# A change to a kernel

A Trainium2 kernel in raw Bass. Each change is traced through the code before it is run; then its result is given, and at the end why.

## The reference

~~~python
import numpy as np
import jax
import jax.numpy as jnp
def _softmax(x, axis=-1):
    return jax.nn.softmax(x, axis=axis)
def _gelu(x):
    return jax.nn.gelu(x, approximate=True)
def _silu(x):
    return jax.nn.silu(x)
def _sigmoid(x):
    return jax.nn.sigmoid(x)
def _layernorm(x, axis=-1, eps=1e-05):
    m = jnp.mean(x, axis=axis, keepdims=True)
    v = jnp.var(x, axis=axis, keepdims=True)
    return (x - m) / jnp.sqrt(v + eps)
def _scatter_add(tgt, idx, src, axis=0):
    return tgt.at[idx].add(src)
def _segment_sum(src, seg, n):
    return jax.ops.segment_sum(src, seg, n)
kernel_name = 'mk_xattn_ffn_d1_seqx_r8_694b48'
def setup_inputs(seed: int=0):
    np.random.seed(seed)
    _w = jnp.asarray
    def _rec_inputs():
        import jax
        import jax.numpy as jnp
        _rk = jax.random.key(seed)
        x = -0.0002928 + 1 * jax.random.normal(jax.random.fold_in(_rk, 1), (8, 256, 128), jnp.float32)
        _lenS = 256 - jax.random.randint(jax.random.fold_in(_rk, 7), (8,), 0, max(1, 256 // 4) + 1, jnp.int32)
        _lenS2 = 512 - jax.random.randint(jax.random.fold_in(_rk, 8), (8,), 0, max(1, 512 // 4) + 1, jnp.int32)
        _ctx_2048P = jax.random.normal(jax.random.fold_in(_rk, 11), (8, 16, 256), jnp.float32)
        _ctx_2048c = jax.random.dirichlet(jax.random.fold_in(_rk, 511), 0.3 * jnp.ones((16,), jnp.float32), (8, 512))
        _ctx_2048t = jnp.einsum('bsk,bkd->bsd', _ctx_2048c, _ctx_2048P)
        _ctx_2048t = _ctx_2048t * jax.lax.rsqrt(jnp.mean(jnp.square(_ctx_2048t)) + 1e-12) * 0.953939
        ctx_2048 = -0.000514642 + 1.00011 * (_ctx_2048t + 0.3 * jax.random.normal(jax.random.fold_in(_rk, 611), (8, 512, 256), jnp.float32))
        return (x, ctx_2048)
    x, ctx_2048 = _rec_inputs()
    def _L0_xattn_setup():
        import jax, jax.numpy as jnp
        import numpy as np
        NUM_HEADS = 16
        key = jax.random.key(seed)
        ks = jax.random.split(key, 5)
        dim = 128
        B, N, N_c = (4, 128, 32)
        x = jax.random.normal(ks[0], (B, N, dim), dtype=jnp.float32)
        context = jax.random.normal(ks[1], (B, N_c, 2 * dim), dtype=jnp.float32)
        w_qkv = jax.random.normal(ks[2], (3 * dim, dim), dtype=jnp.float32) * 0.02
        w_proj = jax.random.normal(ks[3], (dim, dim), dtype=jnp.float32) * 0.02
        b_proj = jax.random.normal(ks[4], (dim,), dtype=jnp.float32) * 0.02
        return {'x': x, 'context': context, 'w_qkv': w_qkv, 'w_proj': w_proj, 'b_proj': b_proj}
    _L0_xattn_all = _L0_xattn_setup()
    _L0_xattn_in = {k: v for k, v in _L0_xattn_all.items() if k in ('w_qkv', 'w_proj', 'b_proj')}
    del _L0_xattn_all
    def _L0_ffn_setup():
        import jax, jax.numpy as jnp
        import numpy as np
        E, K = (8, 2)
        key = jax.random.key(seed)
        ks = jax.random.split(key, 5)
        B, S, H, I = (2, 128, 128, 512)
        scale_h = 1.0 / np.sqrt(H)
        scale_i = 1.0 / np.sqrt(I)
        return {'hidden_states': jax.random.normal(ks[0], (B, S, H), jnp.float32), 'conf_w': jax.random.normal(ks[1], (E, H), jnp.float32) * 0.1 * scale_h, 'conf_b': jnp.zeros((E,), jnp.float32), 'gate_w': jax.random.normal(ks[2], (E, I, H), jnp.float32) * scale_h, 'up_w': jax.random.normal(ks[3], (E, I, H), jnp.float32) * scale_h, 'down_w': jax.random.normal(ks[4], (E, H, I), jnp.float32) * scale_i, 'wealth': jnp.ones((E,), jnp.float32)}
    _L0_ffn_all = _L0_ffn_setup()
    _L0_ffn_in = {k: v for k, v in _L0_ffn_all.items() if k in ('conf_w', 'conf_b', 'gate_w', 'up_w', 'down_w', 'wealth')}
    del _L0_ffn_all
    return {'x': x, 'ctx_2048': ctx_2048, 'L0_xattn_w_qkv': _L0_xattn_in['w_qkv'], 'L0_xattn_w_proj': _L0_xattn_in['w_proj'], 'L0_xattn_b_proj': _L0_xattn_in['b_proj'], 'L0_ffn_conf_w': _L0_ffn_in['conf_w'], 'L0_ffn_conf_b': _L0_ffn_in['conf_b'], 'L0_ffn_gate_w': _L0_ffn_in['gate_w'], 'L0_ffn_up_w': _L0_ffn_in['up_w'], 'L0_ffn_down_w': _L0_ffn_in['down_w'], 'L0_ffn_wealth': _L0_ffn_in['wealth']}
def reference(x, ctx_2048, L0_xattn_w_qkv, L0_xattn_w_proj, L0_xattn_b_proj, L0_ffn_conf_w, L0_ffn_conf_b, L0_ffn_gate_w, L0_ffn_up_w, L0_ffn_down_w, L0_ffn_wealth):
    import jax
    import jax.numpy as jnp
    def _L0_xattn_ref(x, context, w_qkv, w_proj, b_proj):
        import jax, jax.numpy as jnp
        import numpy as np
        NUM_HEADS = 16
        B, N, C = x.shape
        H = NUM_HEADS
        D = C // H
        scale = D ** (-0.5)
        qkv = (x @ w_qkv.T).reshape(B, N, 3, H, D).transpose(2, 0, 3, 1, 4)
        q, k, v = (qkv[0], qkv[1], qkv[2])
        N_c = context.shape[1]
        kv = context.reshape(B, N_c, 2, H, D).transpose(2, 0, 3, 1, 4)
        extra_k, extra_v = (kv[0], kv[1])
        k = jnp.concatenate([extra_k, k], axis=2)
        v = jnp.concatenate([extra_v, v], axis=2)
        dtype = q.dtype
        attn = jnp.einsum('bhnd,bhmd->bhnm', q * scale, k).astype(jnp.float32)
        attn = jax.nn.softmax(attn, axis=-1).astype(dtype)
        out = jnp.einsum('bhnm,bhmd->bhnd', attn, v)
        out = out.transpose(0, 2, 1, 3).reshape(B, N, C)
        return out @ w_proj.T + b_proj
    def _L0_ffn_ref(hidden_states, conf_w, conf_b, gate_w, up_w, down_w, wealth):
        import jax, jax.numpy as jnp
        import numpy as np
        E, K = (8, 2)
        x = hidden_states
        confidences = jax.nn.sigmoid(jnp.einsum('bsh,eh->bse', x, conf_w) + conf_b)
        bids = confidences * wealth
        top_bids, selected_experts = jax.lax.top_k(bids, K)
        sorted_bids = -jnp.sort(-bids, axis=-1)
        payments = jnp.broadcast_to(sorted_bids[..., K:K + 1], top_bids.shape)
        routing_weights = jax.nn.softmax(top_bids, axis=-1)
        combine = jnp.sum(jax.nn.one_hot(selected_experts, E, dtype=x.dtype) * routing_weights[..., None], axis=2)
        def ffn(gw, uw, dw):
            g = jnp.einsum('bsh,ih->bsi', x, gw)
            u = jnp.einsum('bsh,ih->bsi', x, uw)
            return jnp.einsum('bsi,hi->bsh', jax.nn.silu(g) * u, dw)
        expert_out = jax.vmap(ffn)(gate_w, up_w, down_w)
        output = jnp.einsum('ebsh,bse->bsh', expert_out, combine)
        return output
    x = x + _L0_xattn_ref(_layernorm(x, axis=-1), ctx_2048, L0_xattn_w_qkv, L0_xattn_w_proj, L0_xattn_b_proj)
    x = x + _L0_ffn_ref(_layernorm(x, axis=-1), L0_ffn_conf_w, L0_ffn_conf_b, L0_ffn_gate_w, L0_ffn_up_w, L0_ffn_down_w, L0_ffn_wealth)
    return x
_drawn_inputs = setup_inputs
def setup_inputs(seed=0):
    import zlib
    import numpy as np
    out = dict(_drawn_inputs(seed))
    spreads = {'L0_ffn_conf_b': (0.0, 0.1), 'L0_ffn_wealth': (1.0, 0.2)}
    factors = {'L0_xattn_w_qkv': 5.619}
    for name, (base, spread) in spreads.items():
        noise = np.random.default_rng([zlib.crc32(name.encode()), seed]).standard_normal(out[name].shape)
        drawn = base * np.exp(spread * noise) if base else spread * noise
        out[name] = jnp.asarray(drawn.astype(out[name].dtype))
    for name, factor in factors.items():
        out[name] = (out[name] * factor).astype(out[name].dtype)
    return out
~~~

## The kernel

This version passes the check below. Parts that the changes do not touch are left out, as marked.

~~~python
from contextlib import ExitStack
import numpy as np
import concourse.bass as bass
from concourse import mybir
F32 = mybir.dt.float32
F32R = mybir.dt.float32r
I32 = mybir.dt.int32
ALU = mybir.AluOpType
ACT = mybir.ActivationFunctionType
AX = mybir.AxisListType
P = 128
B, N, C = 8, 256, 128
NC_ = 512
HEADS, D = 16, 8
QT = N // P
CT = NC_ // P
KT = CT + QT
KEYS = KT * P
TILES = B * QT
G = 4
T = HEADS // G
QUADS = B * T
ROWS = 32
SCALE = float(D) ** -0.5
EPS = 1e-5
E, I = 8, 512
IC = I // P
BANK = 512
def wait_for(engine, sem, value):
    if not isinstance(value, int) or value > 0:
        engine.wait_ge(sem, value)
def layernorm(vec, act, src, dst, stats, aggr, rstd, done):
    stats_in, aggr_in, std_in, rstd_in, norm_out = done
    def vector_stats():
        for i in range(TILES):
            vec.bn_stats(stats[:, i, :], src[:, i, :])\
               .then_inc(stats_in, 1)
        for i in range(TILES):
            vec.wait_ge(stats_in, i + 1)
            vec.bn_aggr(aggr[:, i, :], stats[:, i, :]).then_inc(aggr_in, 1)
    def scalar_std(eps):
        act.wait_ge(aggr_in, TILES)
        act.activation(rstd[:, 0, :], aggr[:, :, 1], ACT.Sqrt, bias=eps, scale=1.0).then_inc(std_in, 1)
    def vector_norm(i, first=False):
        if first:
            vec.wait_ge(std_in, 1)
            vec.reciprocal(rstd[:, 1, :], rstd[:, 0, :]).then_inc(rstd_in, 1)
            vec.wait_ge(rstd_in, 1)
        vec.tensor_scalar(dst[:, i, :], src[:, i, :], aggr[:, i, 0:1], rstd[:, 1, i:i + 1],
                          ALU.subtract, ALU.mult).then_inc(norm_out, 1)
    return vector_stats, scalar_std, vector_norm
XUNITS = 2 * KT
MUNITS = G + G // 2
GROUPS = 6
OWN = NC_
RING = 3
PAIR = G // 2
TILE = P // 2
STEP = 4
MAX_ROW = 3
def attend(nc, m, d):
    with ExitStack() as ctx:
        sem = lambda name: ctx.enter_context(nc.semaphore(name))
        sb = lambda name, shape, dt=F32: ctx.enter_context(nc.sbuf_tensor(name, shape, dt))
        psum = lambda name, banks=1: ctx.enter_context(nc.psum_tensor(name, [P, banks * BANK], F32))
# ... lines 66 to 69 left out
        values_const, maxes_const = sem("values_const"), sem("maxes_const")
# ... lines 71 to 74 left out
        ctx_split, own_split, own_first = sem("ctx_split"), sem("own_split"), sem("own_first")
        bias_added = sem("bias_added")
        rows_in, max_in = [sem(f"rows_in{t}") for t in range(T)], [sem(f"max_in{t}") for t in range(T)]
# ... lines 78 to 94 left out
        masked = sb("masked", [P, 2, 2, PAIR, N])
# ... lines 96 to 98 left out
        value_cols = sb("value_cols", [P, T, KT, G, ROWS])
# ... lines 100 to 106 left out
        pv_ps = psum("pv_ps")
        parts_f, keys_f, blocks_f, maxT_f = [a[:].bitcast(F32) for a in (parts, keys, blocks, maxT)]
        FIRST = 2 * QT
        block = ctx.enter_context(nc.Block())
        def steps(step):
            for s in range(-2, QUADS + 2):
                step(s, *divmod(s, T))
        has_scores = lambda s: 0 <= s < QUADS
        turns = [("xT", 0), ("kq", 0), ("v", 0), ("xT", 1)]
        for s in range(-2, QUADS + 2):
            b, r = divmod(s, T)
            later = 0 <= b < B - 2
            turns += [("exp", s * XUNITS + u) for u in range(4) if has_scores(s)]
            turns += [("max", s + 1)] if has_scores(s + 1) else []
            turns += [("proj", b - 1)] if r == 1 and b >= 1 else [("kq", b + 2)] if r == 2 and b + 2 < B else []
            turns += [("exp", s * XUNITS + u) for u in range(4, 8) if has_scores(s)]
            turns += [("out", s - 1)] if 1 <= s <= QUADS else []
            turns += [("exp", s * XUNITS + u) for u in range(8, XUNITS) if has_scores(s)]
            turns += [("attnT", b - 1)] if r == 0 and b >= 1 else [("xT", b + 2)] if r == 1 and later else \
                [("v", b + 2)] if r == 2 and b + 2 < B else []
        turn = {unit: n for n, unit in enumerate(turns)}
        taken = {"exp": (exp_done, 1), "max": (maxT_copied, 1), "out": (out_done, 1), "attnT": (attnT_copied, 1),
                 "proj": (proj_done, 1), "xT": (xt_copied, 1), "kq": (kq_copied, 2), "v": (v_copied, 1)}
        def bank(kind, index):
            return ring_ps[turn[kind, index] % RING]
        def free_bank(pe, kind, index):
            n = turn[kind, index]
            if n >= RING:
                before, count = turns[n - RING]
                sem, parts_each = taken[before]
                pe.wait_ge(sem, parts_each * (count + 1))
            return ring_ps[n % RING]
        def load_keysT(engine, c):
            engine.dma_start(raw[:, c % 2, 0:NC_], d["ctx_kT"][c]).then_inc(keysT_in[c % 2], 16)
        def spread_blocks(engine, q):
            c, t = divmod(q, T)
            for j, part in enumerate((0, 0, 1)):
                engine.dma_start(blocks_f[j::STEP, t], masked[ROWS * t:ROWS * (t + 1), c % 2, part])\
                      .then_inc(rows_in[t], 16)
        def mask_queries(engine, c, part):
            spread = [P, PAIR, N]
            return engine.tensor_tensor(masked[:, c % 2, part],
                                        parts_f[:, c % 2, part, KEYS:KEYS + N].unsqueeze(1).to_broadcast(spread),
                                        mask[:].unsqueeze(2).to_broadcast(spread), ALU.mult)
        rows_spread = lambda q: 16 * (6 + 7 * (q // T))
        @block.sync
        def _(sp):
            def load_values(c):
                sp.dma_start(ctx_v[:, c % 2], d["ctx_v"][c].rearrange("(t p) f -> p t f", p=P)).then_inc(values_in[c % 2], 16)
            def spread_rows(q):
                c, t = divmod(q, T)
                high, rest = parts_f[:, c % 2, 0], parts_f[:, c % 2, 1]
                head = slice(ROWS * t, ROWS * (t + 1))
                for j, part in enumerate((high, rest, high)):
                    sp.dma_start(keys_f[j::STEP, t, :], part[head, 0:KEYS]).then_inc(rows_in[t], 16)
                if q:
                    spread_blocks(sp, q)
                if c:
                    sp.dma_start(blocks_f[MAX_ROW::ROWS, t], blocks_f[MAX_ROW + STEP::ROWS, t])\
                      .then_inc(rows_in[t], 16)
            x_view = d["x"].rearrange("b (t p) c -> p (b t) c", p=P)
            sp.dma_start(m.x[:, 0:FIRST, :], x_view[:, 0:FIRST, :]).then_inc(x_in[0], 16)
            sp.dma_start(wqkv[:], d["w_qkvT"]).then_inc(w_in, 16)
            sp.dma_start(m.x[:, FIRST:, :], x_view[:, FIRST:, :]).then_inc(x_in[1], 16)
            load_keysT(sp, 1)
            load_values(0)
            sp.dma_start(bias[:], d["b_proj"].rearrange("(a c) -> a c", a=1).to_broadcast([P, C])).then_inc(bias_in, 16)
            sp.dma_start(wproj[:], d["w_projT"]).then_inc(proj_in, 16)
            load_values(1)
            sp.wait_ge(blocks_zero, T)
            sp.wait_ge(rows_const, 1)
            sp.wait_ge(ctx_split, 2)
            sp.wait_ge(own_first, 2)
            spread_rows(0)
            sp.wait_ge(own_first, 4)
            for q in range(1, T):
                spread_rows(q)
            def step(s, b, r):
                if r == 0 and 0 <= b < B - 2:
                    sp.wait_ge(ctx_split, 2 * b + 2)
                    load_keysT(sp, b + 2)
                if r == 1 and 0 <= b < B - 2:
                    sp.wait_ge(values_ready, 2 * T * (b + 1))
                    load_values(b + 2)
                if has_scores(s + 1):
                    sp.wait_ge(maxT_copied, s + 2)
                    q = (s + 1) % T
                    sp.dma_start(blocks_f[MAX_ROW::ROWS, q], maxT_f[:, (s + 1) % 2, :]).then_inc(max_in[q], 16)
                if 4 <= s < 4 + 2 * E:
                    e, (w, src) = (s - 4) % E, ((m.gate, "gateT"), (m.up, "upT"))[(s - 4) // E]
                    sp.dma_start(w[:, e, :], d[src][e]).then_inc(m.gate_up_in, 16)
                if has_scores(s) and s + T < QUADS:
                    c = (s + T) // T
                    sp.wait_ge(ctx_split, 2 * c + 2)
                    sp.wait_ge(own_split, 4 * c)
                    sp.wait_ge(exp_filled, (s + 1) * XUNITS)
                    spread_rows(s + T)
            steps(step)
        @block.gpsimd
        def _(pool):
            heads = lambda ap: ap.rearrange("p k (g d) -> p k g d", d=D)
            def split(done, before, c, cols):
                pool.tensor_copy(parts[:, c % 2, 0, cols], raw[:, c % 2, cols]).then_inc(done, 1)
                pool.wait_ge(done, before + 1)
                pool.tensor_tensor(parts[:, c % 2, 1, cols], raw[:, c % 2, cols], parts[:, c % 2, 0, cols], ALU.subtract)\
                    .then_inc(done, 1)
            def split_context(c):
                pool.wait_ge(keysT_in[c % 2], 16 * (c // 2 + 1))
                if c >= 2:
                    for t in range(T):
                        pool.wait_ge(rows_in[t], rows_spread(T * (c - 2)))
                split(ctx_split, 2 * c, c, slice(0, NC_))
            def split_own(c):
                pool.wait_ge(kq_copied, 2 * c + 2)
                split(own_split, 4 * c - 4, c, slice(OWN, OWN + 2 * N))
                for part in range(2):
                    pool.wait_ge(own_split, 4 * c - 3 + part)
                    mask_queries(pool, c, part).then_inc(own_split, 1)
            def fill_values(q):
                c, t = divmod(q, T)
                cols = slice(G * D * t, G * D * (t + 1))
                if t == 0:
                    pool.wait_ge(values_in[c % 2], 16 * (c // 2 + 1))
                    pool.wait_ge(v_copied, c + 1)
                pool.tensor_copy(value_cols[:, t, 0:CT, :, 0:D], heads(ctx_v[:, c % 2, :, cols])).then_inc(values_ready, 1)
                pool.tensor_copy(value_cols[:, t, CT:KT, :, 0:D], heads(own_v[:, c % 2, :, cols])).then_inc(values_ready, 1)
            def add_bias(c):
                pool.wait_ge(norm_out, QT * (c + 1))
                tiles = m.x[:, QT * c:QT * (c + 1), :]
                pool.tensor_tensor(tiles, tiles, bias[:].unsqueeze(1).to_broadcast([P, QT, C]), ALU.add)\
                    .then_inc(bias_added, 1)
            pool.memset(m.eps[:], EPS).then_inc(const_done, 1)
            pool.memset(m.ident[:], 0.0).then_inc(ident_zero, 1)
            pool.wait_ge(ident_zero, 1)
            pool.affine_select(out=m.ident[:], in_=m.ident[:], compare_op=ALU.not_equal, fill=1.0, base=0,
                               pattern=[[-1, P]], channel_multiplier=1).then_inc(ident_done, 1)
            for t in range(T):
                pool.memset(blocks[:, t].bitcast(F32), 0.0).then_inc(blocks_zero, 1)
            split_context(0)
            pool.wait_ge(ident_done, 1)
            pool.tensor_copy(ident_r[:], m.ident[:]).then_inc(ident_done, 1)
            pool.memset(maxes[:].bitcast(F32), 0.0).then_inc(maxes_const, 1)
            pool.memset(m.ones[:], 1.0)
            pool.memset(value_cols[:, :, :, :, D:D + 1], 1.0).then_inc(values_const, 1)
            pool.memset(value_cols[:, :, :, :, D + 1:ROWS], 0.0).then_inc(values_const, 1)
            split_context(1)
            for q in range(3):
                fill_values(q)
            pool.wait_ge(bias_in, 16)
            pool.wait_ge(mask_ready, 2)
            def step(s, b, r):
                if has_scores(s + 1):
                    par, q = (s + 1) % 2, s + 1
                    slots = maxes[:, par, :, 0:2 * G].rearrange("p q (a h g) -> p a h g q", a=2, h=2)
                    all_max = rowmax[:, par].rearrange("p (a g) q -> p a g q", a=2)
                    pool.wait_ge(rowmax_ready, q + 1)
                    if q == 0:
                        pool.wait_ge(maxes_const, 1)
                    if q >= 2:
                        pool.wait_ge(maxT_filled, q - 1)
                    pool.tensor_copy(slots[:, :, 0], all_max).then_inc(split_max, 1)
                    pool.wait_ge(split_max, 2 * q + 1)
                    pool.tensor_tensor(slots[:, :, 1], all_max, slots[:, :, 0], ALU.subtract).then_inc(split_max, 1)
                if 0 <= s and s + 3 < QUADS:
                    wait_for(pool, pv_filled, s)
                    fill_values(s + 3)
                if r == 3 and b == -1:
                    split_own(1)
                    add_bias(0)
                    add_bias(1)
                if 0 <= b < B - 2:
                    if r == 1:
                        add_bias(b + 2)
                    if r == 2:
                        split_context(b + 2)
                    if r == 3:
                        split_own(b + 2)
            steps(step)
        @block.scalar
        def _(act):
            def deviation(first, last, done):
                act.wait_ge(aggr_in, last)
                act.activation(rstd[:, 0, first:last], aggr[:, first:last, 1], ACT.Sqrt, bias=m.eps[:], scale=1.0)\
                   .then_inc(std_in, 1)
            def copy_xT(c):
                act.wait_ge(xt_filled, c + 1)
                wait_for(act, v_filled, c)
                act.activation(xnT[:], bank("xT", c)[:, 0:N], ACT.Copy).then_inc(xt_copied, 1)
            def copy_keys_queries(c):
                act.wait_ge(kq_filled, c + 1)
                if c == 2:
                    act.wait_ge(own_first, 2)
                if c > 2:
                    act.wait_ge(own_split, 4 * (c - 2))
                act.activation(raw[:, c % 2, OWN:OWN + N], bank("kq", c)[:, 0:N], ACT.Copy).then_inc(kq_copied, 1)
                act.activation(raw[:, c % 2, OWN + N:OWN + 2 * N], bank("kq", c)[:, N:2 * N], ACT.Copy, scale=SCALE)\
                   .then_inc(kq_copied, 1)
            def copy_values(c):
                act.wait_ge(v_filled, c + 1)
                if c >= 2:
                    act.wait_ge(values_ready, 2 * T * (c - 1))
                act.activation(own_v[:, c % 2], bank("v", c)[:, 0:QT * C].rearrange("p (q c) -> p q c", c=C), ACT.Copy)\
                   .then_inc(v_copied, 1)
            load_keysT(act, 0)
            act.wait_ge(const_done, 1)
            act.activation(warm[:, 0:1], m.eps[:], ACT.Sqrt)
            deviation(0, FIRST, 1)
            copy_xT(0)
            copy_keys_queries(0)
            copy_values(0)
            act.wait_ge(blocks_zero, T)
            act.wait_ge(own_first, 4)
            spread_blocks(act, 0)
            copy_xT(1)
            deviation(FIRST, TILES, 2)
            act.activation(warm[:, 1:2], m.eps[:], ACT.Exp)
            def step(s, b, r):
                par = s % 2
                for u in range(XUNITS):
                    if u == 4:
                        if 1 <= s <= QUADS:
                            act.wait_ge(pv_filled, s)
                            wait_for(act, out_filled, s - 1)
                            act.activation(pv_sb[:], pv_ps[:, 0:N], ACT.Copy).then_inc(pv_copied, 1)
                        if has_scores(s + 1):
                            act.wait_ge(maxT_filled, s + 2)
                            if s + 1 >= 2:
                                act.wait_ge(max_in[(s - 1) % T], 16 * ((s - 1) // T + 1))
                            act.activation(maxT[:, (s + 1) % 2, :], bank("max", s + 1)[0:2 * G, 0:N].bitcast(F32R), ACT.Copy)\
                               .then_inc(maxT_copied, 1)
                        if r == 2 and b + 2 < B:
                            copy_keys_queries(b + 2)
                    if has_scores(s):
                        if u == 0:
                            wait_for(act, pv_filled, s - 1)
                        k, a = divmod(u, 2)
                        act.wait_ge(exp_filled, s * XUNITS + u + 1)
                        act.activation(probs[par][:, k, PAIR * a:PAIR * (a + 1)],
                                       bank("exp", s * XUNITS + u)[:].rearrange("p (g n) -> p g n", n=N), ACT.Exp).then_inc(exp_done, 1)
                if r == 0 and b >= 1:
                    act.wait_ge(attnT_filled, b)
                    wait_for(act, proj_filled, b - 1)
                    act.activation(attnT[:], bank("attnT", b - 1)[:, 0:QT * P].rearrange("p (q n) -> p q n", n=P), ACT.Copy)\
                       .then_inc(attnT_copied, 1)
                if r == 1 and 0 <= b < B - 2:
                    copy_xT(b + 2)
                if r == 2 and b + 2 < B:
                    copy_values(b + 2)
            steps(step)
        @block.vector
        def _(vec):
            def statistics(first, last):
                for i in range(first, last):
                    vec.bn_stats(stats[:, i, :], m.x[:, i, :]).then_inc(stats_in, 1)
                for i in range(first, last):
                    vec.wait_ge(stats_in, i + 1)
                    vec.bn_aggr(aggr[:, i, :], stats[:, i, :]).then_inc(aggr_in, 1)
            def inverse(first, last, count):
                vec.wait_ge(std_in, count)
                vec.reciprocal(rstd[:, 1, first:last], rstd[:, 0, first:last]).then_inc(rstd_in, 1)
                vec.wait_ge(rstd_in, count)
            def normalize_x(c):
                for i in range(QT * c, QT * (c + 1)):
                    vec.tensor_scalar(xn[:, i, :], m.x[:, i, :], aggr[:, i, 0:1], rstd[:, 1, i:i + 1],
                                      ALU.subtract, ALU.mult).then_inc(norm_out, 1)
            def reduce_unit(q, w):
                par = q % 2
                vec.wait_ge(max_filled, q * MUNITS + w + 1)
                if w < G:
                    g, i = divmod(w, QT)
                    out, bank = max_part[:, par, 0, :, g, i], max_ps[w % 2][:].rearrange("p (a n) -> p a n", n=NC_)
                else:
                    out, bank = max_part[:, par, 1, :, w - G], max_ps[w % 2][:].rearrange("p (a q n) -> p a q n", a=2, n=N)
                vec.reduce_max(out, bank, axis=AX.X).then_inc(max_done, 1)
            def row_maxima(q):
                par = q % 2
                vec.wait_ge(max_done, q * MUNITS + MUNITS)
                wait_for(vec, split_max, 2 * (q - 1))
                merged = max_part[:, par].rearrange("p k a g q -> p k (a g) q")
                vec.tensor_tensor(rowmax[:, par], merged[:, 0], merged[:, 1], ALU.max)\
                   .then_inc(rowmax_ready, 1)
# ... lines 388 to 405 left out
            vec.wait_ge(ident_done, 1)
            vec.tensor_reduce(head_hot[:], m.ident[:].rearrange("p (h d) -> p h d", d=D), axis=AX.X, op=ALU.add)\
               .then_inc(mask_ready, 1)
            vec.wait_ge(mask_ready, 1)
            vec.tensor_reduce(mask[:], head_hot[:].rearrange("p (t g) -> p g t", g=PAIR), axis=AX.X, op=ALU.add)\
               .then_inc(mask_ready, 1)
            statistics(FIRST, FIRST + 4)
            vec.wait_ge(mask_ready, 2)
            own = slice(OWN, OWN + 2 * N)
            vec.wait_ge(kq_copied, 2)
            vec.tensor_copy(parts[:, 0, 0, own], raw[:, 0, own]).then_inc(own_first, 1)
            vec.wait_ge(own_first, 1)
            vec.tensor_tensor(parts[:, 0, 1, own], raw[:, 0, own], parts[:, 0, 0, own], ALU.subtract).then_inc(own_first, 1)
            for part in range(2):
                vec.wait_ge(own_first, part + 1)
                mask_queries(vec, 0, part).then_inc(own_first, 1)
            statistics(FIRST + 4, TILES)
            inverse(FIRST, TILES, 2)
            def step(s, b, r):
                for w in range(MUNITS):
                    if has_scores(s + 2):
                        reduce_unit(s + 2, w)
                    if w == 1 and r == 1 and b >= 1:
                        vec.wait_ge(proj_filled, b)
                        vec.wait_ge(bias_added, b)
                        tiles = m.x[:, QT * (b - 1):QT * b, :]
                        vec.tensor_tensor(tiles, bank("proj", b - 1)[:, 0:QT * C].rearrange("p (q c) -> p q c", c=C), tiles,
                                          ALU.add)\
                           .then_inc(proj_done, 1)
                    if w == 1 and r == 0 and 0 <= b < B - 2:
                        normalize_x(b + 2)
                    if w == 3 and 1 <= s <= QUADS:
                        normalize(s - 1)
                if has_scores(s + 2):
                    row_maxima(s + 2)
            steps(step)
        @block.tensor
        def _(pe):
            def transpose_x(c):
                pe.wait_ge(norm_out, QT * (c + 1))
                ps = free_bank(pe, "xT", c)
                for q in range(QT):
                    mm = pe.transpose(ps[:, q * P:(q + 1) * P], xn[:, QT * c + q, :], m.ident[:])
                mm.then_inc(xt_filled, 1)
            def project_keys_queries(c):
                pe.wait_ge(xt_copied, c + 1)
                ps = free_bank(pe, "kq", c)
                pe.matmul(ps[:, 0:N], wqkv[:, C:2 * C], xnT[:], start=True, stop=True)
                pe.matmul(ps[:, N:2 * N], wqkv[:, 0:C], xnT[:], start=True, stop=True).then_inc(kq_filled, 1)
            def project_values(c):
                ps = free_bank(pe, "v", c)
                for q in range(QT):
                    mm = pe.matmul(ps[:, q * C:(q + 1) * C], xnT[:, q * P:(q + 1) * P], wqkv[:, 2 * C:3 * C],
                                   start=True, stop=True)
                mm.then_inc(v_filled, 1)
            def max_half(q, w, a):
                t, rows = q % T, slice(TILE * a, TILE * (a + 1))
                if w == 0 and a:
                    pe.wait_ge(rows_in[t], rows_spread(q))
                if a:
                    wait_for(pe, max_done, q * MUNITS + w - 1)
# ... lines 467 to 477 left out
            def transpose_maxima(q):
                pe.wait_ge(split_max, 2 * q + 2)
                ps = free_bank(pe, "max", q)[:].bitcast(F32R)
                for i in range(QT):
                    mm = pe.transpose(ps[:, i * P:(i + 1) * P], maxes[:, q % 2, i, :], ident_r[:])
                mm.then_inc(maxT_filled, 1)
            def exp_unit(q, u):
                t, (k, a) = q % T, divmod(u, 2)
                rows = slice(TILE * a, TILE * (a + 1))
                if u == 0:
                    pe.wait_ge(max_in[t], 16 * (q // T + 1))
                ps = free_bank(pe, "exp", q * XUNITS + u)
                pe.matmul(ps[:], keys[rows, t, k * P:(k + 1) * P], blocks[rows, t], start=True, stop=True)\
                  .then_inc(exp_filled, 1)
            def pv_tile(q, k):
# ... lines 493 to 497 left out
                for g in range(G):
                    mm = pe.matmul(pv_ps[ROWS * g:ROWS * (g + 1), 0:N], value_cols[:, t, k, g, :],
                                   probs[q % 2][:, k, g, :], start=(k == 0), stop=(k == KT - 1))
                if k == KT - 1:
                    mm.then_inc(pv_filled, 1)
            def transpose_out(q):
                pe.wait_ge(pv_copied, q + 1)
                ps = free_bank(pe, "out", q)
                for i in range(QT):
                    mm = pe.transpose(ps[:, i * P:(i + 1) * P], pv_sb[:, i * P:(i + 1) * P], m.ident[:])
                mm.then_inc(out_filled, 1)
            def transpose_attention(b):
                pe.wait_ge(out_done, T * (b + 1))
                ps = free_bank(pe, "attnT", b)
                for i in range(QT):
                    mm = pe.transpose(ps[:, i * P:(i + 1) * P], attn[:, i, :], m.ident[:])
                mm.then_inc(attnT_filled, 1)
            def project_out(b):
                pe.wait_ge(attnT_copied, b + 1)
                ps = free_bank(pe, "proj", b)
                for i in range(QT):
                    mm = pe.matmul(ps[:, i * C:(i + 1) * C], attnT[:, i, :], wproj[:], start=True, stop=True)
                mm.then_inc(proj_filled, 1)
            pe.wait_ge(ident_done, 1)
            transpose_x(0)
            pe.wait_ge(w_in, 16)
            project_keys_queries(0)
            project_values(0)
            transpose_x(1)
            pe.wait_ge(ident_done, 2)
            pe.wait_ge(values_const, 2)
            pe.wait_ge(proj_in, 16)
            pe.wait_ge(rows_const, 1)
            def step(s, b, r):
                for i in range(GROUPS):
                    for a in range(2):
                        if has_scores(s + 2):
                            max_half(s + 2, i, 1 - a)
                        if has_scores(s):
                            exp_unit(s, 2 * i + a)
                    if i == 1:
                        if has_scores(s - 1):
                            for k in (4, 5):
                                pv_tile(s - 1, k)
                        if has_scores(s + 1):
                            transpose_maxima(s + 1)
                        if r == 1 and b >= 1:
                            project_out(b - 1)
                        if r == 2 and b + 2 < B:
                            project_keys_queries(b + 2)
                    if i in (3, 5) and has_scores(s):
                        for k in (i - 3, i - 2):
                            pv_tile(s, k)
                    if i == 3 and 1 <= s <= QUADS:
                        transpose_out(s - 1)
                    if i == 5:
                        if r == 0 and b >= 1:
                            transpose_attention(b - 1)
                        if r == 1 and 0 <= b < B - 2:
                            transpose_x(b + 2)
                        if r == 2 and b + 2 < B:
                            project_values(b + 2)
            steps(step)
class Memory:
    def __init__(self, nc, ctx):
        sb = lambda name, shape, dt=F32: ctx.enter_context(nc.sbuf_tensor(name, shape, dt))
        self.x = sb("x", [P, TILES, C])
        self.gate, self.up = sb("gate", [P, E, I]), sb("up", [P, E, I])
        self.ones = sb("ones", [P, P])
        self.eps = sb("eps_sb", [P, 1])
        self.ident = sb("ident", [P, P])
        self.gate_up_in = ctx.enter_context(nc.semaphore("gate_up_in"))
def build(nc, d, out):
    with ExitStack() as ctx:
        m = Memory(nc, ctx)
        attend(nc, m, d)
        experts(nc, m, d, out)
SLOTS = (2 * TILES * P + E * (P - 1)) // P
SLOTS_PAD = -(-SLOTS // 4) * 4
PICKS = 2 * TILES * P
VECTOR_SLOTS = 5 * TILES // 4
CHUNKS = 4
def experts(nc, m, d, out):
    with ExitStack() as ctx:
        sem = lambda name: ctx.enter_context(nc.semaphore(name))
        sb = lambda name, shape, dt=F32: ctx.enter_context(nc.sbuf_tensor(name, shape, dt))
        psum = lambda name: ctx.enter_context(nc.psum_tensor(name, [P, BANK], F32))
# ... lines 585 to 599 left out
        y_stored = [sem(f"y_stored{i}") for i in range(4)]
# ... lines 601 to 606 left out
        h_dram = nc.dram_tensor("h_rows", (TILES * P, C), F32, kind="Internal").ap()
        outs_dram = nc.dram_tensor("pick_outs", (PICKS + SLOTS_PAD * P, C), F32, kind="Internal").ap()
# ... lines 609 to 616 left out
        before = sb("before", [P, P])
# ... lines 618 to 651 left out
        y_out = sb("y_out", [P, 4, C])
# ... lines 653 to 657 left out
        CONSTS = 8
        block = ctx.enter_context(nc.Block())
        def slots(engine, step, last):
            for j in range(8):
                step(*divmod(j, 4))
            with engine.Fori(2, SLOTS_PAD // 4 - 1) as i:
                for r in range(4):
                    step(i, r)
            for r in range(last - (SLOTS_PAD - 4)):
                step(SLOTS_PAD // 4 - 1, r)
        def exists(i, r, shift):
            return not isinstance(i, int) or 0 <= 4 * i + r + shift < SLOTS_PAD
        def hot_slot(engine, k):
            return engine.tensor_scalar(slot_hot[:, k, :], slot_of[:], slot[:, k:k + 1], pick_id[:, k:k + 1],
                                        ALU.is_equal, ALU.mult)
        @block.sync
        def _(sp):
            sp.dma_start(conf_w[:], d["conf_wT"]).then_inc(router_in, 16)
            sp.dma_start(conf_rows[:, 0:E], d["conf_b"].rearrange("(a e) -> a e", a=1)).then_inc(router_in, 16)
            sp.dma_start(conf_rows[:, E:2 * E], d["wealth"].rearrange("(a e) -> a e", a=1)).then_inc(router_in, 16)
            sp.dma_start(down[:], d["downT"].rearrange("e (c p) h -> p e c h", p=P)).then_inc(down_in, 16)
            for k in range(4):
                sp.wait_ge(ln[4], (k + 1) * 4)
                sp.dma_start(h_dram[k * 4 * P:(k + 1) * 4 * P, :].rearrange("(t p) c -> p t c", p=P),
                             h[:, k * 4:(k + 1) * 4, :]).then_inc(h_stored, 16)
            for r in range(4):
                sp.wait_ge(y_stored[r], 16 * (SLOTS_PAD // 4))
            for c in range(CHUNKS):
                for k in range(2):
                    n = TILES // CHUNKS
                    first_row = (k * TILES + c * n) * P
                    sp.dma_start(y_in[:, k, c * n:(c + 1) * n, :],
                                 outs_dram[first_row:first_row + n * P, :].rearrange("(t p) c -> p t c", p=P))\
                      .then_inc(y_loaded[c], 16)
        @block.gpsimd
        def _(pool):
            iota = lambda out, pattern, base, per_partition: pool.iota(
                out, pattern=pattern, base=base, channel_multiplier=per_partition,
                allow_small_or_imprecise_dtypes=True).then_inc(const_ready, 1)
            pool.memset(earlier[:], 1.0).then_inc(const_start, 1)
            pool.memset(before[:], 1.0).then_inc(const_start, 1)
            iota(tile_start[:], [[0, E], [P, TILES]], 0, 0)
            iota(slot_index[:], [[1, SLOTS_PAD], [0, E]], 0, 0)
            iota(lane_index[:], [[1, P]], 0, 0)
            iota(slot_of[:], [[1, SLOTS_PAD]], 0, 0)
            iota(pick_id[:], [[P, 2 * TILES]], 1, 1)
            iota(spare_id[:], [[P, SLOTS_PAD]], PICKS + 1, 1)
            pool.memset(picks[:, TILES, :].bitcast(F32), 0.0).then_inc(const_ready, 1)
            pool.memset(ones_r[:].bitcast(F32), 1.0).then_inc(const_ready, 1)
            pool.wait_ge(const_start, 2)
            pool.affine_select(out=earlier[:], in_=earlier[:], compare_op=ALU.is_gt, fill=0.0, base=0,
                               pattern=[[1, E], [-1, E]], channel_multiplier=0).then_inc(mask_ready, 1)
            pool.affine_select(out=before[:], in_=before[:], compare_op=ALU.is_gt, fill=0.0, base=0,
                               pattern=[[1, P]], channel_multiplier=-1).then_inc(mask_ready, 1)
            pool.wait_ge(mask_ready, 2)
            pool.tensor_copy(before_r[:], before[:]).then_inc(count_consts, 1)
            pool.wait_ge(const_ready, CONSTS)
            pool.wait_ge(lanes_ready, 2)
            for k in range(VECTOR_SLOTS, 2 * TILES):
                hot_slot(pool, k).then_inc(late_slot, 1)
            pool.wait_ge(h_stored, 64)
            pool.wait_ge(sources_ready, 2)
            def load(j):
                if j >= 4:
                    pool.wait_ge(xT_filled, j - 3)
                pool.indirect_dma_start(x_in[:, j % 4, :], None, h_dram,
                                        bass.IndirectOffsetOnAxis(ap=source[:, j:j + 1], axis=0))\
                    .then_inc(x_loaded[j % 4], 16)
            def store(j):
                pool.wait_ge(y_copied, j + 1)
                pool.indirect_dma_start(outs_dram, bass.IndirectOffsetOnAxis(ap=target[:, j:j + 1], axis=0),
                                        y_out[:, j % 4, :], None).then_inc(y_stored[j % 4], 16)
            for j in range(3):
                load(j)
            for j in range(SLOTS_PAD + 2):
                if j + 3 < SLOTS_PAD:
                    load(j + 3)
                if j >= 2:
                    store(j - 2)
        @block.scalar
        def _(act):
            _, scalar_std, _ = layernorm(None, act, m.x, h, stats, aggr, rstd, ln)
            scalar_std(m.eps[:])
            for k in range(4):
                act.wait_ge(ht_filled, k + 1)
                act.activation(hT[:, k * BANK:(k + 1) * BANK], t_ps[k % 2][:], ACT.Copy).then_inc(ht_copied, 1)
            act.wait_ge(logits_done, 1)
            act.activation(bids[:], z[:], ACT.Sigmoid).then_inc(conf_done, 1)
            act.wait_ge(gap_ready, 2)
            act.activation(weight[:], gap[:], ACT.Sigmoid).then_inc(weights_done, 1)
            def stage(j, r):
                e = act.value_load(table[0:1, bass.ds(j, 1)], min_val=0, max_val=E - 1)
                wait_for(act, up_filled, j - 1)
                act.activation(staged[:, r % 2, 0], m.gate[:, bass.ds(e, 1), :].rearrange("p a i -> p (a i)"), ACT.Copy)\
                   .then_inc(gate_staged, 1)
                act.activation(staged[:, r % 2, 1], m.up[:, bass.ds(e, 1), :].rearrange("p a i -> p (a i)"), ACT.Copy)\
                   .then_inc(up_staged, 1)
            def step(i, r):
                j = 4 * i + r
                if exists(i, r, 1):
                    stage(j + 1, r + 1)
                if exists(i, r, 0):
                    act.wait_ge(gate_filled, j + 1)
                    wait_for(act, act_done, j - 1)
                    act.activation(silu[:, r % 2, :], gate_ps[r % 2][:], ACT.Silu).then_inc(silu_done, 1)
            act.wait_ge(table_ready, 1)
            act.wait_ge(m.gate_up_in, 32 * E)
            stage(0, 0)
            slots(act, step, SLOTS_PAD)
            n = TILES // CHUNKS
            for c in range(CHUNKS):
                act.wait_ge(summed, 2 * n * (c + 1))
                act.dma_start(out.rearrange("b (t p) c -> p (b t) c", p=P)[:, c * n:(c + 1) * n, :],
                              m.x[:, c * n:(c + 1) * n, :]).then_inc(stored, 16)
            act.wait_ge(stored, 16 * CHUNKS)
        @block.vector
        def _(vec):
# ... lines 775 to 783 left out
            vec.tensor_tensor(z[:], up_ps[1][:, 0:TILES * E].rearrange("p (t e) -> p t e", e=E),
                              over_tiles(conf_all[:, 0, :]), ALU.add).then_inc(logits_done, 1)
            steps = [0]
            def then(op):
                steps[0] += 1
                op.then_inc(route, 1)
                vec.wait_ge(route, steps[0])
# ... lines 791 to 800 left out
            then(vec.tensor_reduce(rank[:], pair[:], axis=AX.X, op=ALU.add))
            vec.tensor_scalar(picks[:, 0:TILES, :], rank[:], 1.5, None, ALU.is_lt).then_inc(picks_ready, 1)
            for k in range(2):
                op = vec.tensor_scalar(top[:, k], rank[:], float(k), None, ALU.is_equal)
# ... lines 805 to 842 left out
            then(vec.tensor_scalar(second[:], found[:], float(TILES * P) + 0.5, float(TILES * P), ALU.is_gt, ALU.mult))
            vec.scalar_tensor_tensor(target[:], spare[:], -1.0, found[:], ALU.add, ALU.add).then_inc(sources_ready, 1)
            then(vec.tensor_tensor(token[:], found[:], second[:], ALU.subtract))
            vec.tensor_scalar(source[:], token[:], -1.0, 0.0, ALU.add, ALU.max).then_inc(sources_ready, 1)
            def copy_xT(j, r):
                vec.wait_ge(xT_filled, j + 1)
                wait_for(vec, up_filled, j - 1)
                vec.tensor_copy(xT[:, r % 2, :], xT_ps[:, 0:P]).then_inc(xT_copied, 1)
            def step(i, r):
                j = 4 * i + r
                if exists(i, r, 1):
                    copy_xT(j + 1, r + 1)
                if exists(i, r, 0):
                    vec.wait_ge(silu_done, j + 1)
                    vec.wait_ge(up_filled, j + 1)
                    wait_for(vec, y_filled, j - 1)
                    vec.tensor_tensor(hiddenT[:, r % 2].rearrange("p c n -> p (c n)"), up_ps[r % 2][:], silu[:, r % 2, :], ALU.mult)\
                       .then_inc(act_done, 1)
                if exists(i, r, -1):
                    vec.wait_ge(y_filled, j)
                    if not isinstance(i, int) or j >= 5:
                        vec.wait_ge(y_stored[(r - 1) % 4], (i if r >= 1 else i - 1) * 16)
                    vec.tensor_copy(y_out[:, (r - 1) % 4, :], y_ps[:, 0:C]).then_inc(y_copied, 1)
            copy_xT(0, 0)
            slots(vec, step, SLOTS_PAD + 1)
            for t in range(TILES):
# ... lines 869 to 872 left out
                for k in range(2):
                    if k:
                        vec.wait_ge(summed, 2 * t + 1)
                    vec.scalar_tensor_tensor(m.x[:, t, :], y_in[:, k, t, :], weight[:, k, t, :], m.x[:, t, :],
                                             ALU.mult, ALU.add).then_inc(summed, 1)
        @block.tensor
        def _(pe):
            def logits(k):
                for i in range(4 * k, 4 * k + 4):
                    mm = pe.matmul(up_ps[1][:, i * E:(i + 1) * E], hT[:, i * P:(i + 1) * P], conf_w[:], start=True, stop=True)
                return mm
            def idle(turns):
                for _ in range(turns):
                    pe.matmul(spare_ps[:, 0:P], m.ident[:], m.ident[:], start=True, stop=True)
# ... lines 887 to 929 left out
            def expert(j):
                return pe.value_load(table[0:1, bass.ds(j, 1)], min_val=0, max_val=E - 1)
            def transpose_x(i, r, shift):
                j, r4 = 4 * i + r + shift, (r + shift) % 4
                pe.wait_ge(x_loaded[r4], (i + (r + shift) // 4) * 16 + 16)
                wait_for(pe, xT_copied, j)
                pe.transpose(xT_ps[:, 0:P], x_in[:, r4, :], m.ident[:]).then_inc(xT_filled, 1)
            def hidden_rows(ps, weights, x):
                for c in range(IC):
                    mm = pe.matmul(ps[:, c * P:(c + 1) * P], weights[:, c * P:(c + 1) * P], x, start=True, stop=True)
                return mm
            def step(i, r):
                j = 4 * i + r
                if exists(i, r, 0):
                    pe.wait_ge(xT_copied, j + 1)
                    pe.wait_ge(gate_staged, j + 1)
                    wait_for(pe, silu_done, j - 1)
                    hidden_rows(gate_ps[r % 2], staged[:, r % 2, 0], xT[:, r % 2, :]).then_inc(gate_filled, 1)
                    pe.wait_ge(up_staged, j + 1)
                    wait_for(pe, act_done, j - 1)
                    hidden_rows(up_ps[r % 2], staged[:, r % 2, 1], xT[:, r % 2, :]).then_inc(up_filled, 1)
                if exists(i, r, 1):
                    transpose_x(i, r, 1)
                if exists(i, r, -1):
                    e = expert(j - 1)
                    pe.wait_ge(act_done, j)
                    wait_for(pe, y_copied, j - 1)
                    for c in range(IC):
                        mm = pe.matmul(y_ps[:, 0:C], hiddenT[:, (r - 1) % 2, c, :],
                                       down[:, bass.ds(e, 1), c, :].rearrange("p a h -> p (a h)"),
                                       start=(c == 0), stop=(c == IC - 1))
                    mm.then_inc(y_filled, 1)
            transpose_x(0, 0, 0)
            slots(pe, step, SLOTS_PAD + 1)
def kernel(x, ctx_2048, L0_xattn_w_qkv, L0_xattn_w_proj, L0_xattn_b_proj, L0_ffn_conf_w, L0_ffn_conf_b,
# ... lines 965 to 976 left out
    d = {k: nc.dram_tensor(f"{k}_dram", a.shape, mybir.dt.from_np(a.dtype), kind="ExternalInput").ap() for k, a in arrays.items()}
    out = nc.dram_tensor("out_dram", (B, N, C), F32, kind="ExternalOutput").ap()
# ... lines 979 to 982 left out
~~~

## The check

Each version is built for the chip and then run in the instruction-level simulator with its race detector on. The run must end, and the outputs must be finite and agree with the reference within bounds. A version can fail by a data race, a semaphore race, a deadlock, NaN or inf, wrong values, a read of memory that it has not written, or a refusal by the build. The simulator fills memory that was never written with NaN and refuses most reads of bytes that still belong to an earlier tile.

## Change 1, to the kernel above

~~~diff
--- before.py
+++ after.py
@@ -726,7 +726,7 @@
             def store(j):
                 pool.wait_ge(y_copied, j + 1)
                 pool.indirect_dma_start(outs_dram, bass.IndirectOffsetOnAxis(ap=target[:, j:j + 1], axis=0),
-                                        y_out[:, j % 4, :], None).then_inc(y_stored[j % 4], 16)
+                                        y_out[:, j % 4, :], None, compute_op=ALU.add).then_inc(y_stored[j % 4], 16)
             for j in range(3):
                 load(j)
             for j in range(SLOTS_PAD + 2):
~~~

### Trace

1. The diff has one hunk. In `store(j)` on the Pool queue, the scatter from `y_out[:, j % 4, :]` to `outs_dram` at rows `target[:, j:j + 1]` gains `compute_op=ALU.add`. The DMA was a plain write and now accumulates. Buffers touched: `y_out` (source), `outs_dram` (destination), `target` (index). Semaphores touched: `y_copied` (waited), `y_stored[j % 4]` (incremented by 16). No count, shape or slot changes.

2. Is the operation legal on this queue? The store is `pool.indirect_dma_start`, so it is software-generated. The Trainium skill's page "DMA: Bandwidth & Descriptors" ties per-element accumulate to the GpSimd path and discusses an indirect scatter with accumulate-add. `y_out` is built by `sb("y_out", [P, 4, C])` with default F32, and `outs_dram` is declared F32, so there is no cast. The operand is acceptable and gives no ground for a build refusal.

3. Semaphore traffic for the first trips: `store(0)` runs at loop j = 2, after `pool.wait_ge(y_copied, 1)`, and adds 16 to `y_stored[0]`. `store(1)` waits for 2 and adds to `y_stored[1]`. `store(4)` waits for 5 and adds the second 16 to `y_stored[0]`.

4. SLOTS = (2·16·128 + 8·127)/128 = 5112/128, which floors to 39; SLOTS_PAD is 40. The last store is j = 39, at loop j = 41, on `y_stored[3]`. Each of the four semaphores ends at 160, and SP waits for `16 * (SLOTS_PAD // 4)` = 160 on each. Counts match before and after the change.

5. Is the source slot safe? At slot i = 1, r = 1, j = 5, VectorE waits for `y_stored[0]` ≥ 16 before writing `y_out[:, 0, :]` for expert slot 4. In a middle trip, i = 5, r = 2, j = 22, it waits for `y_stored[1]` ≥ 80, the five stores 1, 5, 9, 13, 17, and then writes slot 1 for store 21. The accumulate reads the same source bytes as the copy did, so this ordering still holds.

6. Do rows repeat, so that an addition would be lost or doubled? `iota(pick_id[:], [[P, 2 * TILES]], 1, 1)` gives ids 1 to 4096 across partitions and picks. `spare_id` starts at PICKS + 1 = 4097 and covers 40·128 further ids. `target` is `spare - 1 + found`. The destination has PICKS + 5120 = 9216 rows, which fits separate pick and spare ranges. The exact forming of `spare` lies in omitted lines. With the intended distinct ids, each row gets one contribution, so neither duplicates nor overlapping in-flight stores touch the same bytes. Two stores can still be in flight together: `store(1)` does not wait for `y_stored[0]`. The skill warns that accumulates on shared bytes need a wait. Distinct rows would avoid the overlap, although the hidden construction leaves this not fully provable.

7. What does the accumulate read? An accumulating DMA reads its destination and writes it later, by the same skill page. The question is who wrote `outs_dram` before `store(0)`. It is created by `nc.dram_tensor("pick_outs", ..., kind="Internal").ap()`, so no input fills it. The printed writers are only the `store` scatters themselves. The constants prepared on Pool in `experts` are `earlier`, `before`, `before_r`, the iotas, `picks` and `ones_r`; none targets `outs_dram`. SP writes `h_dram`, a different tensor, and uses `outs_dram` only as the source of `y_in`. Omitted setup and routing lines are not guessed at; no printed line clears the tensor, and the passing plain scatter needed no clearing.

8. Following `store(0)`: for partition 0 it reads the row `target[0, 0]` of `pick_outs`, 128 fp32 values that nothing has written. The simulator has NaN in those bytes. NaN plus the expert value is NaN. If that read is let through, every picked row becomes NaN, and SP's load into `y_in` reads it. The row's distinctness makes this worse, since no earlier store has initialised it.

9. The remaining readers: SP's loads wait for all four `y_stored` totals, so they come after every accumulate. No wait cycle is added, because the same Pool instruction increments the same semaphore once.

10. Ranking: the read of never-written `outs_dram` rows happens at the first store, on every schedule. NaN in the picked rows is its later consequence. A race between in-flight accumulates is less likely because the intended row sets are disjoint. The forecast is failure by a read of unwritten DRAM, with a report of NaN as the nearest alternative.

Verdict before the run: it reads memory that it has not written, or goes out of bounds (chance of passing: 5 in 100).

### Result

The version produced NaN or inf.

~~~text
NonfiniteError: pick_outs has 65536 nan elements, 100%
~~~

## Trying a fix

Steps 7 and 8 found it. `pick_outs` is `outs_dram`; 65536 elements match one SP chunk load, 512 rows by 128 columns, all NaN. A repair must supply zeros in all 9216 rows before `store(0)`; `y_out`, idle until its first copy, can be their source.

~~~diff
--- before.py
+++ after.py
@@ -599,4 +599,5 @@
         x_loaded = [sem(f"x_loaded{i}") for i in range(4)]
         y_stored = [sem(f"y_stored{i}") for i in range(4)]
+        zero_ready, outs_cleared = sem("zero_ready"), sem("outs_cleared")
         xT_filled, xT_copied = sem("xT_filled"), sem("xT_copied")
         gate_filled, up_filled = sem("gate_filled"), sem("up_filled")
@@ -657,4 +658,5 @@
         xT_ps, y_ps = t_ps
         CONSTS = 8
+        CLEARS = (PICKS + SLOTS_PAD * P) // (4 * P)
         block = ctx.enter_context(nc.Block())
         def slots(engine, step, last):
@@ -677,4 +679,8 @@
             sp.dma_start(conf_rows[:, E:2 * E], d["wealth"].rearrange("(a e) -> a e", a=1)).then_inc(router_in, 16)
             sp.dma_start(down[:], d["downT"].rearrange("e (c p) h -> p e c h", p=P)).then_inc(down_in, 16)
+            sp.wait_ge(zero_ready, 1)
+            for k in range(CLEARS):
+                sp.dma_start(outs_dram[k * 4 * P:(k + 1) * 4 * P, :].rearrange("(t p) c -> p t c", p=P),
+                             y_out[:]).then_inc(outs_cleared, 16)
             for k in range(4):
                 sp.wait_ge(ln[4], (k + 1) * 4)
@@ -695,4 +701,5 @@
                 out, pattern=pattern, base=base, channel_multiplier=per_partition,
                 allow_small_or_imprecise_dtypes=True).then_inc(const_ready, 1)
+            pool.memset(y_out[:], 0.0).then_inc(zero_ready, 1)
             pool.memset(earlier[:], 1.0).then_inc(const_start, 1)
             pool.memset(before[:], 1.0).then_inc(const_start, 1)
@@ -717,4 +724,5 @@
                 hot_slot(pool, k).then_inc(late_slot, 1)
             pool.wait_ge(h_stored, 64)
+            pool.wait_ge(outs_cleared, 16 * CLEARS)
             pool.wait_ge(sources_ready, 2)
             def load(j):
@@ -865,4 +873,5 @@
                     vec.tensor_copy(y_out[:, (r - 1) % 4, :], y_ps[:, 0:C]).then_inc(y_copied, 1)
             copy_xT(0, 0)
+            vec.wait_ge(outs_cleared, 16 * CLEARS)
             slots(vec, step, SLOTS_PAD + 1)
             for t in range(TILES):
~~~

Eighteen stores of 512 rows clear all 9216 rows, and Pool and VectorE both wait for the full 288. Thus no accumulate reads an unwritten row, and no copy overwrites `y_out` while it still supplies zeros. SP waits only for Pool's first memset, so no cycle forms. The patch adds two semaphores and no buffer. Remaining risks are the semaphore budget and a race report between in-flight accumulates, whose distinct rows rest on left-out lines; both look small. Chance of passing: 86 in 100.

The patched version passed the check.

The pass confirms that zeros in all 9216 rows before the first add remove the NaN, with the accumulate kept. It does not prove the rows distinct, and the patched version was not run on a chip. The patch cures the fault. The claim before the run that a repair must zero all 9216 rows before `store(0)` is too strong: each row needs its zeros only before its own first add, and SP reads back only the first 4096 rows, so no printed line needs the spare rows cleared. Pool's wait is more than needed: VectorE's wait already orders each store through `y_copied`, and Pool's also holds back the first `load` calls, which do not touch `outs_dram`.

## Why change 1 failed

The rule that decides the case comes from the Trainium skill's DMA page: an accumulating DMA reads its destination and writes it later. Before the change the plain scatter overwrote each row and never read the old bytes, so the unfilled `kind="Internal"` tensor was safe.

A chip is exposed too: it would add to whatever HBM holds in those rows, which no printed line clears. The change was not run on a chip.

The trace in hindsight. Steps 7 and 8 decided the case and hold on the point that matters: nothing printed fills `outs_dram`, and the accumulate reads it. Step 10 is false where it expects "failure by a read of unwritten DRAM": the accumulating read was let through, and the report was a `NonfiniteError` on `pick_outs`. Step 8 had allowed for this with "If that read is let through". Step 8 is wrong that distinct rows make this worse: an earlier accumulate into the same row would itself have left NaN there. Recounting steps 3 to 5 gives the same values: SLOTS_PAD 40, 160 per semaphore, 80 for store 21. Step 6 rested on left-out lines for the forming of `spare`.

To carry over. When a plain DMA write is turned into an accumulating one, find who initialises each destination row whose sum is read later, before the first add to that row; in this simulator an unfilled internal DRAM tensor turned up as NaN, not as a refused read.
